# Block of vocabulary-routed experts, two mixture layers and masked context attention

A Trainium2 kernel in raw Bass, and a series of changes to it. Each change is traced through the code, then its result is given.

The kernel runs a first expert layer chosen by token id, a group-limited mixture layer, masked attention over a context, and a second mixture layer, with a normalisation before each and the sums added back into `x`. Many products are formed as three float32r matmuls: the scalar engine rounds an operand into a `_hi` buffer, the vector or GpSimd engine writes the remainder into a `_lo` buffer, and the tensor engine accumulates in `ps`. The expert weights of the two mixture layers pass through the two slots of `w_raw`, which the sync engine refills by DMA, and from there into the two slots of `w_hi` and `w_lo`. Banks 0 to 3 of `ps` hold hidden, gate and up products, attention scores and transposed exponentials; banks 4 to 7 are `y_bank`, for sums, other transposes and logits. Every order between engines comes from counting semaphores, mostly one increment per unit, half or group.

## The inputs

The reference program's inputs, by name, type and shape:

~~~text
x: float32 [4, 256, 256]
itok_BxS_13_99985: int32 [4, 256]
ctx_2048: float32 [4, 256, 256]
mask_BxS2_bk0: bool [4, 256]
L0_ffn_gate_w: float32 [32, 256]
L0_ffn_w11: float32 [32, 128, 256]
L0_ffn_w33: float32 [32, 128, 256]
L0_ffn_w22: float32 [32, 256, 128]
L0_ffn_sw1: float32 [256, 256]
L0_ffn_sw2: float32 [256, 256]
L0_ffn_sw3: float32 [256, 256]
L1_ffn_router_w: float32 [256, 8]
L1_ffn_gate_up_w: float32 [8, 256, 256]
L1_ffn_down_w: float32 [8, 128, 256]
L1_ffn_shared_gate_w: float32 [256, 128]
L1_ffn_shared_up_w: float32 [256, 128]
L1_ffn_shared_down_w: float32 [128, 256]
~~~

## The kernel

This version passes the check below. Parts that the changes do not touch are left out, as marked.

~~~python
from contextlib import ExitStack
import concourse.bass as bass
from concourse import mybir
P = 128
F32 = mybir.dt.float32
F32R = mybir.dt.float32r
I32 = mybir.dt.int32
U32 = mybir.dt.uint32
U8 = mybir.dt.uint8
ALU = mybir.AluOpType
ACT = mybir.ActivationFunctionType
AX_X = mybir.AxisListType.X
EPS = 1e-5
VOCAB = 12500
ROUTE_SCALE = 2.5
GROUPS, TOP_GROUPS, TOP_K0, TOP_K1 = 8, 4, 6, 2
MASKED = 1e30
WARM_UP = 18
def block_kernel(nc, x_in, tok_in, ctx_in, ctxT_in, mask_in, gate0_in, w0_in, gate1_in, w1_in, out):
    B, S, D = x_in.shape
    T = B * S
    NT = T // P
    HW = T // 2
    TH = NT // 2
    NP = NT // 2
    C = D // P
    NEX, M = ctx_in.shape[:2]
    FC = M // P
    NA = NEX * FC
    U = [w0_in.shape[0], w1_in.shape[0]]
    E = [gate0_in.shape[2], gate1_in.shape[2]]
    SH = [U[0] - E[0], U[1] - E[1]]
    BK = [1, 3]
    GU = 4 * P
    WC = GU + D
    PER_EXPERT = VOCAB // NEX
    W = [w0_in, w1_in]
    assert HW == 512 and C == 2 and FC == 2 and S == 2 * P
    assert U[0] % 2 == 0 and U[1] % 2 == 1 and SH == [2, 1]
    cT_dram = [nc.dram_tensor(f"coef{l}_dram", (P, NT * 32), F32, kind="Internal").ap() for l in range(2)]
    with ExitStack() as stack:
        def sb(name, shape, dt=F32):
            return stack.enter_context(nc.sbuf_tensor(name, shape, dt))
        def sem(name):
            return stack.enter_context(nc.semaphore(name))
        ps = stack.enter_context(nc.psum_tensor("ps", [P, 8, HW], F32))
        def gate_bank(b):
            return ps[:, 2 * b, :]
        def up_bank(b):
            return ps[:, 2 * b + 1, :]
        def y_bank(c, h):
            return ps[:, 4 + 2 * c + h, :]
        def half(h):
            return slice(HW * h, HW * h + HW)
# ... lines 55 to 106 left out
        e_eq = sb("e_eq", [P, NT, E[1], TOP_K1])
        e_w = sb("e_w", [P, NT, E[1], TOP_K1])
        mask_w = sb("mask_w", [P, B, M // 4], I32)
        mask_f = sb("mask_f", [P, B, M])
        mask_big = sb("mask_big", [P, B, M])
        valid = sb("valid", [P, B])
        negsc = sb("negsc", [P, NT, M])
        negmax = sb("negmax", [P, NT])
        esum = sb("esum", [P, NT])
        erec = sb("erec", [P, NT])
        escale = sb("escale", [P, NT])
        ex = yT[:, :, :].rearrange("p c n -> p (c n)").rearrange("p (t m) -> p t m", m=M)
        exT = sb("exT", [P, NT, FC, P])
# ... lines 120 to 155 left out
        logits_done = [sem(f"logits_done{l}") for l in range(2)]
        scores_done = [sem(f"scores_done{l}") for l in range(2)]
        route = [sem(f"route_step{l}") for l in range(2)]
        probs_done, iota_done = sem("probs_done"), sem("iota_f_done")
        ctrn_done = [sem(f"ctrn_done{l}") for l in range(2)]
        c_stored = [sem(f"c_stored{l}") for l in range(2)]
        s_done, sc_done = sem("s_done"), sem("sc_done")
        e_done, eT_done, eT_copied, pv_done = sem("e_done"), sem("eT_done"), sem("eT_copied"), sem("pv_done")
        rec_done, escale_done = sem("rec_done"), sem("escale_done")
        stored = sem("stored")
        x_v = x_in.rearrange("b s d -> (b s) d").rearrange("(t p) d -> p t d", p=P)
        out_v = out.rearrange("b s d -> (b s) d").rearrange("(t p) d -> p t d", p=P)
        UNIT_FIRST = [(0, 0), (0, 1), (1, 0), (1, 1)]
        HALF_FIRST = [(0, 0), (1, 0), (0, 1), (1, 1)]
# ... lines 170 to 173 left out
        def _(sp):
            def load_x(p):
                sp.dma_start(x[:, 2 * p:2 * p + 2, :], x_v[:, 2 * p:2 * p + 2, :]).then_inc(x_loaded[p], 16)
            def load_ctxT(e):
                sp.dma_start(ctxT_sb[:, e, :, :], ctxT_in[e].rearrange("(c p) m -> p c m", p=P))\
                  .then_inc(ctxT_loaded[e], 16)
            def load_w(l, n, s):
                sp.dma_start(w_raw[:, s, :], W[l][n, :, :]).then_inc(w_loaded[l][s], 16)
            def load_w_again(l, n, s):
                sp.wait_ge(wgu_lo[l], n - 1)
                sp.wait_ge(wdn_lo[l], n - 1)
                load_w(l, n, s)
            def load_c_row(l, n, s):
                rows = cT_dram[l].rearrange("(q e) x -> e q x", q=4)
                sp.dma_start(coef[:, s, :, :], rows[n - SH[l], :, :].partition_broadcast(P))\
                  .then_inc(c_loaded[l][s], 16)
            def load_c(l, n, s):
                sp.wait_ge(act_done[l + 1], 2 * n - 2)
                load_c_row(l, n, s)
            def store_c(l):
                sp.wait_ge(ctrn_done[l], 2 - l)
                sp.dma_start(cT_dram[l], ctrn[l][:, :, :].rearrange("p t j -> p (t j)")).then_inc(c_stored[l], 16)
                sp.wait_ge(c_stored[l], 16)
            load_x(0)
            load_x(1)
            load_ctxT(0)
            load_x(2)
            load_x(3)
            sp.dma_start(tok[:, :], tok_in.partition_broadcast(P)).then_inc(tok_loaded, 16)
            for e in range(1, NEX):
                load_ctxT(e)
            load_w(0, 0, 0)
            load_w(0, 1, 1)
            sp.dma_start(gate[0][:, :, :], gate0_in).then_inc(gates_loaded, 16)
            sp.dma_start(gate[1][:, :, :], gate1_in).then_inc(gates_loaded, 16)
            sp.dma_start(ctx_sb[:, :, :, :], ctx_in.rearrange("b (c p) d -> p b c d", p=P)).then_inc(ctx_loaded, 16)
            sp.dma_start(mask_w[:, :, :], mask_in.partition_broadcast(P)).then_inc(mask_loaded, 16)
            load_w_again(0, 2, 0)
            load_w_again(0, 3, 1)
            store_c(0)
            load_c(0, 2, 0)
            load_c(0, 3, 1)
            with sp.Fori(2, U[0] // 2) as i:
                for s in range(2):
                    load_w_again(0, 2 * i + s, s)
                    load_c(0, 2 * i + s, s)
            sp.wait_ge(wgu_lo[0], U[0])
            sp.wait_ge(wdn_lo[0], U[0])
            load_w(1, 0, 0)
            load_w(1, 1, 1)
            load_w_again(1, 2, 0)
            load_w_again(1, 3, 1)
            store_c(1)
            sp.wait_ge(act_done[1], 2 * U[0])
            load_c_row(1, 1, 1)
            load_c(1, 2, 0)
            load_c(1, 3, 1)
            with sp.Fori(2, U[1] // 2) as i:
                for s in range(2):
                    load_w_again(1, 2 * i + s, s)
                    load_c(1, 2 * i + s, s)
            load_w_again(1, U[1] - 1, 0)
            load_c(1, U[1] - 1, 0)
            for p in range(NP):
                sp.wait_ge(x_new[4], p + 1)
                sp.dma_start(out_v[:, 2 * p:2 * p + 2, :], x[:, 2 * p:2 * p + 2, :]).then_inc(stored, 16)
            sp.wait_ge(stored, 16 * NP)
        @block.gpsimd
        def _(pool):
            pool.memset(neghalf[:, :], -0.5).then_inc(neghalf_ready, 1)
            pool.memset(ident[:, :], 0.0).then_inc(ident_zero, 1)
            pool.wait_ge(ident_zero, 1)
            pool.affine_select(out=ident[:, :], in_=ident[:, :], compare_op=ALU.not_equal, fill=1.0,
# ... lines 247 to 249 left out
            def inverse_std(k, p):
                r = slice(2 * p, 2 * p + 2)
                pool.wait_ge(mv_done[k], 2 * p + 2)
                pool.tensor_scalar(veps[:, r], meanvar[:, r, 1], EPS, None, ALU.add).then_inc(ve_done[k], 1)
                pool.wait_ge(ve_done[k], p + 1)
                pool.tensor_tensor(rstd[:, r], veps[:, r], neghalf[:, :], ALU.pow).then_inc(rs_done[k], 1)
                pool.wait_ge(rs_done[k], p + 1)
                t = 2 * p + 1
                pool.tensor_scalar(shift[:, t:t + 1], meanvar[:, t, 0:1], rstd[:, t:t + 1], -1.0,
                                   ALU.mult, ALU.mult).then_inc(sh_done[k], 1)
            def split_act(j, g, b, s, h, read):
                pool.wait_ge(act_hi_done[j], g + 1)
                if read is not None:
                    pool.wait_ge(down_done[j], read)
                pool.tensor_tensor(act_lo[:, s, h, :], act[:, b, :], act_hi[:, s, h, :].bitcast(F32),
                                   ALU.subtract).then_inc(act_lo_done[j], 1)
            def split_a(g):
                split_act(0, g, g % 2, g // 2 % 2, g % 2, g - 3 if g >= 4 else None)
            for p in range(NP):
                inverse_std(0, p)
            for g in range(NA + 5):
                split_a(g)
            inverse_std(1, 0)
            inverse_std(1, 1)
# ... lines 274 to 300 left out
        def _(a):
            def round_gate_up(l, q, s, reuse=True):
                a.wait_ge(w_loaded[l][s], 16 * q + 16)
                if reuse:
                    a.wait_ge(gu_done[l + 1], 4 * q + 2 * s - 2)
                a.activation(w_hi[:, s, 0:GU], w_raw[:, s, 0:GU], ACT.Copy).then_inc(wgu_hi[l], 1)
            def round_down(l, q, s, reuse=True):
                if reuse:
                    a.wait_ge(down_done[l + 1], 4 * q + 2 * s - 2)
                a.activation(w_hi[:, s, GU:WC], w_raw[:, s, GU:WC], ACT.Copy).then_inc(wdn_hi[l], 1)
            def evac_y(k, j, downs, h):
                a.wait_ge(down_done[j], downs)
                for c in range(C):
                    a.activation(yT[:, c, half(h)], y_bank(c, h), ACT.Copy).then_inc(y_evac[k], 1)
            def norm_odd(k, p):
                t = 2 * p + 1
                a.wait_ge(sh_done[k], p + 1)
                a.activation(hn[:, t, :], x[:, t, :], ACT.Identity, bias=shift[:, t:t + 1],
                             scale=rstd[:, t:t + 1]).then_inc(h_odd[k], 1)
            def turned_hi(k, h):
                a.wait_ge(h_turned[k], h + 1)
                for c in range(C):
                    a.activation(hT_hi[:, c, half(h)], y_bank(c, h), ACT.Copy).then_inc(hi_done[k], 1)
            def turned_whole(k, h):
                a.wait_ge(h_turned[k], h + 1)
                for c in range(C):
                    a.activation(hT[:, c, half(h)], y_bank(c, h), ACT.Copy).then_inc(hT_done[k], 1)
            def turned_both(k, h):
                turned_whole(k, h)
                rounded(k, h)
# ... lines 331 to 338 left out
            def silu_gate(j, g, b, fresh=False):
                a.wait_ge(gate_done[j], g + 1)
                silu(j, g, b, gate_bank(b), fresh)
            def silu_gated(g, b):
                a.wait_ge(gated_done, g - 2 * SH[1] + 1)
                silu(2, g, b, gated[:, b, :])
            def round_act(j, g, b, n, s, h, reuse=True):
                a.wait_ge(act_done[j], g + 1)
                if reuse:
                    a.wait_ge(down_done[j], 2 * n + h - 3)
                a.activation(act_hi[:, s, h, :], act[:, b, :], ACT.Copy).then_inc(act_hi_done[j], 1)
# ... lines 350 to 387 left out
            def round_ctxT(e):
                a.wait_ge(ctxT_loaded[e], 16)
                a.activation(ctxT_hi[:, e, :, :], ctxT_sb[:, e, :, :], ACT.Copy).then_inc(ctx_hi_done, 1)
            a.wait_ge(neghalf_ready, 1)
            a.activation(warm[:, :], neghalf[:, :], ACT.Silu)
            norm_odd(0, 0)
            round_ctxT(0)
            norm_odd(0, 1)
            turned_hi(0, 0)
            norm_odd(0, 2)
            norm_odd(0, 3)
            def silu_a(g):
                a.wait_ge(gu_done[0], g + 1)
                silu(0, g, g % 2, ps[:, g % 4, :], fresh=(g < 2))
            def round_a(g):
                a.wait_ge(act_done[0], g + 1)
                if g >= 4:
                    a.wait_ge(down_done[0], g - 3)
                a.activation(act_hi[:, g // 2 % 2, g % 2, :], act[:, g % 2, :], ACT.Copy).then_inc(act_hi_done[0], 1)
            def sigmoid_scores(h):
                a.wait_ge(logits_done[0], h + 1)
# ... lines 409 to 411 left out
            for g in range(NA + 4):
                silu_a(g)
                if g % 2 == 0 and g // 2 + 1 < NEX:
                    round_ctxT(g // 2 + 1)
                if g >= 1:
                    round_a(g - 1)
                if g == 0:
                    turned_hi(0, 1)
                if g == 6:
                    round_gate_up(0, 0, 0, False)
                    round_down(0, 0, 0, False)
                if g == 8:
                    round_gate_up(0, 0, 1, False)
                    round_down(0, 0, 1, False)
            round_a(NA + 3)
            evac_y(1, 0, NA, 0)
            silu_a(NA + 4)
            round_a(NA + 4)
            silu_a(NA + 5)
            round_a(NA + 5)
            silu_a(NA + 6)
            norm_odd(1, 0)
            norm_odd(1, 1)
            turned_whole(1, 0)
            silu_a(NA + 7)
            round_a(NA + 6)
            rounded(1, 0)
            round_a(NA + 7)
            sigmoid_scores(0)
            evac_y(1, 0, 2 * NA, 1)
            silu_gate(1, 0, 0, fresh=True)
            silu_gate(1, 1, 1, fresh=True)
            round_act(1, 0, 0, 0, 0, 0, False)
            norm_odd(1, 2)
            norm_odd(1, 3)
            round_act(1, 1, 1, 1, 1, 0, False)
            turned_both(1, 1)
            sigmoid_scores(1)
            silu_gate(1, 2, 0)
            round_act(1, 2, 0, 0, 0, 1, False)
            silu_gate(1, 3, 1)
# ... lines 453 to 455 left out
            with a.Fori(1, U[0] // 2 - 1) as q:
                for s in range(2):
                    step(0, q, s)
            tail(0)
            for i in range(NT + 2):
                if i < NT:
                    a.wait_ge(sc_done, i + 1)
                    a.activation(ex[:, i, :], negsc[:, i, :], ACT.Exp, bias=negmax[:, i:i + 1], scale=-1.0,
                                 accum_out=esum[:, i:i + 1]).then_inc(e_done, 1)
                if i == 0:
                    norm_odd(2, 2)
                    norm_odd(2, 3)
                if i >= 1 and i - 1 < NT:
                    t = i - 1
# ... lines 470 to 472 left out
                if i == 1:
                    turned_whole(2, 1)
                if i == 3:
                    round_gate_up(1, 0, 0, False)
                    round_down(1, 0, 0, False)
                    round_gate_up(1, 0, 1, False)
                    round_down(1, 0, 1, False)
                if i in (5, 7, 9):
                    norm_odd(3, (i - 5) // 2)
                if i == 8:
                    turned_both(3, 0)
            norm_odd(3, 3)
            turned_both(3, 1)
            a.wait_ge(logits_done[1], 1)
            a.activation(scores[:, :, 0:E[1]], y_bank(1, 0)[:, 0:NT * E[1]].rearrange("p (t e) -> p t e", e=E[1]),
                         ACT.Copy).then_inc(scores_done[1], 1)
            silu_gate(2, 0, 0, fresh=True)
            round_act(2, 0, 0, 0, 0, 0, False)
            a.wait_ge(route[1], NT)
            a.activation(probs[:, :, :], top_v[:, :, 0:TOP_K1], ACT.Sigmoid).then_inc(probs_done, 1)
            silu_gate(2, 1, 1, fresh=True)
            round_act(2, 1, 1, 0, 0, 1, False)
            round_gate_up(1, 1, 0)
            silu_gated(2, 0)
            silu_gated(3, 1)
            round_act(2, 2, 0, 1, 1, 0, False)
            round_act(2, 3, 1, 1, 1, 1, False)
            with a.Fori(1, (U[1] - 2) // 2) as q:
                for s in range(2):
                    step(1, q, s)
# ... lines 503 to 505 left out
        def _(v):
            v.memset(ctok[1][:, :, :], 0.0).then_inc(zeroed, 1)
            def add_pair(k, p):
                v.wait_ge(y_turned[k], p + 1)
                v.tensor_tensor(x[:, 2 * p:2 * p + 2, :], x[:, 2 * p:2 * p + 2, :],
                                y_bank(p % 2, p // 2).rearrange("p (t d) -> p t d", d=D),
                                ALU.add).then_inc(x_new[k], 1)
            def moments(k, p):
                for t in (2 * p, 2 * p + 1):
                    if k == 0:
                        v.wait_ge(x_loaded[p], 16)
                    else:
                        v.wait_ge(x_new[k], t + 1 if k == 3 else p + 1)
                    v.bn_stats(stats[:, t, :], x[:, t, :]).then_inc(st_done[k], 1)
                for t in (2 * p, 2 * p + 1):
                    v.wait_ge(st_done[k], t + 1)
                    v.bn_aggr(meanvar[:, t, :], stats[:, t, :]).then_inc(mv_done[k], 1)
            def norm_even(k, p):
                t = 2 * p
                v.wait_ge(rs_done[k], p + 1)
                v.tensor_scalar(hn[:, t, :], x[:, t, :], meanvar[:, t, 0:1], rstd[:, t:t + 1],
                                ALU.subtract, ALU.mult).then_inc(h_even[k], 1)
            def turned_lo(k, h):
                for c in range(C):
                    v.wait_ge(hi_done[k], 2 * h + c + 1)
                    v.tensor_tensor(hT_lo[:, c, half(h)], y_bank(c, h) if k == 0 else hT[:, c, half(h)],
                                    hT_hi[:, c, half(h)].bitcast(F32),
                                    ALU.subtract).then_inc(lo_done[k], 1)
            def rest_gate_up(l, n, s):
                v.wait_ge(wgu_hi[l], n + 1)
                v.tensor_tensor(w_lo[:, s, 0:GU], w_raw[:, s, 0:GU], w_hi[:, s, 0:GU].bitcast(F32),
                                ALU.subtract).then_inc(wgu_lo[l], 1)
            def rest_down(l, n, s):
                v.wait_ge(wdn_hi[l], n + 1)
                v.tensor_tensor(w_lo[:, s, GU:WC], w_raw[:, s, GU:WC], w_hi[:, s, GU:WC].bitcast(F32),
                                ALU.subtract).then_inc(wdn_lo[l], 1)
            def plain(j, g, b, fresh=False):
                v.wait_ge(sil_done[j], g + 1)
                v.wait_ge(gu_done[j], g + 1)
                if not fresh:
                    v.wait_ge(act_lo_done[j], g - 1)
                v.tensor_tensor(act[:, b, :], sil[:, b, :], up_bank(b), ALU.mult).then_inc(act_done[j], 1)
# ... lines 548 to 565 left out
            def routed(l, groups):
                if l == 1:
                    for i, (g, q, s, h) in enumerate(groups):
                        v.wait_ge(c_loaded[1][s], 16 * q + 16 * s)
                        times_prob(g, i, s, h)
                for i, (g, q, s, h) in enumerate(groups):
                    times_up(l + 1, g, i, up_bank(i))
                for i, (g, q, s, h) in enumerate(groups):
                    if l == 0:
                        v.wait_ge(c_loaded[0][s], 16 * q)
                    times_coef(l, g, i, s, h)
# ... lines 577 to 615 left out
            norm_even(0, 2)
            norm_even(0, 3)
            v.wait_ge(tok_loaded, 16)
            for h in range(2):
                v.tensor_scalar(ge1[:, half(h)], tok[:, half(h)], float(PER_EXPERT), None, ALU.is_ge)\
                 .then_inc(ge_done, 1)
                v.wait_ge(ge_done, 3 * h + 1)
                v.scalar_tensor_tensor(ge2[:, half(h)], tok[:, half(h)], float(2 * PER_EXPERT), ge1[:, half(h)],
                                       ALU.is_ge, ALU.add).then_inc(ge_done, 1)
                v.wait_ge(ge_done, 3 * h + 2)
                v.scalar_tensor_tensor(eid[:, half(h)], tok[:, half(h)], float(3 * PER_EXPERT), ge2[:, half(h)],
                                       ALU.is_ge, ALU.add).then_inc(ge_done, 1)
            v.wait_ge(ge_done, 6)
            def masked(g):
                b, n, h = g % 2, g % NA, g // NA
                times_up(0, g, b, ps[:, g % 4, :])
                v.wait_ge(prod_done[0], g + 1)
                if g >= 2:
                    v.wait_ge(act_lo_done[0], g - 1)
                v.scalar_tensor_tensor(act[:, b, :], eid[:, half(h)], float(n // FC), prod[:, b, :],
                                       ALU.is_equal, ALU.mult).then_inc(act_done[0], 1)
            STEPS = 8 + 4 * TH + 9
            K = TOP_K0 - 1
            three = [P, TH, E[0]]
            def route_groups(h):
                r, at = slice(TH * h, TH * h + TH), STEPS * h
                v.wait_ge(scores_done[0], h + 1)
                v.tensor_reduce(gmax[:, r, :], scores[:, r, :].rearrange("p t (g j) -> p t g j", g=GROUPS), AX_X,
                                ALU.max).then_inc(route[0], 1)
                v.wait_ge(route[0], at + 1)
                for t in range(TH):
                    v.max(top_v[:, TH * h + t, :], gmax[:, TH * h + t, :]).then_inc(route[0], 1)
                for t in range(TH):
                    v.wait_ge(route[0], at + 2 + t)
                    v.max_index(top_i[:, TH * h + t, :], top_v[:, TH * h + t, :],
                                gmax[:, TH * h + t, :]).then_inc(route[0], 1)
                at += 1 + 2 * TH
                v.wait_ge(route[0], at)
                v.tensor_copy(top_f[:, r, :], top_i[:, r, :]).then_inc(route[0], 1)
                v.wait_ge(route[0], at + 1)
                four = [P, TH, GROUPS, TOP_GROUPS]
                v.tensor_tensor(g_eq[:, r, :, :],
                                iota_f[:, 0:GROUPS].unsqueeze(1).unsqueeze(3).to_broadcast(four),
                                top_f[:, r, 0:TOP_GROUPS].unsqueeze(2).to_broadcast(four),
                                ALU.is_equal).then_inc(route[0], 1)
                v.wait_ge(route[0], at + 2)
                v.tensor_reduce(g_in[:, r, :], g_eq[:, r, :, :], AX_X, ALU.add).then_inc(route[0], 1)
                v.wait_ge(route[0], at + 3)
                four = [P, TH, GROUPS, E[0] // GROUPS]
                sc_v, si_v, ca_v = (a[:, r, :].rearrange("p t (g j) -> p t g j", g=GROUPS)
                                    for a in (scores, s_in, s_cand))
                v.tensor_tensor(si_v, sc_v, g_in[:, r, :].unsqueeze(3).to_broadcast(four),
                                ALU.mult).then_inc(route[0], 1)
                v.tensor_scalar(gmax[:, r, :], g_in[:, r, :], -1.0, None, ALU.add).then_inc(route[0], 1)
                v.wait_ge(route[0], at + 5)
                v.tensor_tensor(ca_v, si_v, gmax[:, r, :].unsqueeze(3).to_broadcast(four),
                                ALU.add).then_inc(route[0], 1)
            def route_experts(h):
                r, at = slice(TH * h, TH * h + TH), STEPS * h + 2 * TH + 7
                v.wait_ge(route[0], at)
                for t in range(TH):
                    v.max(top_v[:, TH * h + t, :], s_cand[:, TH * h + t, :]).then_inc(route[0], 1)
                for t in range(TH):
                    v.wait_ge(route[0], at + 1 + t)
                    v.max_index(top_i[:, TH * h + t, :], top_v[:, TH * h + t, :],
                                s_cand[:, TH * h + t, :]).then_inc(route[0], 1)
                v.tensor_reduce(w_sum[:, r], top_v[:, r, 0:TOP_K0], AX_X, ALU.add).then_inc(route[0], 1)
                v.tensor_tensor(at_least[:, r, :], s_cand[:, r, :], top_v[:, r, K:K + 1].to_broadcast(three),
                                ALU.is_ge).then_inc(route[0], 1)
                v.tensor_tensor(tied[:, r, :], s_cand[:, r, :], top_v[:, r, K:K + 1].to_broadcast(three),
                                ALU.is_equal).then_inc(route[0], 1)
            def route_weights(h):
                r, at = slice(TH * h, TH * h + TH), STEPS * h + 4 * TH + 7
                v.wait_ge(route[0], at + 1)
                v.reciprocal(w_rec[:, r], w_sum[:, r]).then_inc(route[0], 1)
                v.tensor_copy(top_f[:, r, :], top_i[:, r, :]).then_inc(route[0], 1)
                v.wait_ge(route[0], at + 5)
                v.tensor_tensor(behind[:, r, :], iota_f[:, :].unsqueeze(1).to_broadcast(three),
                                top_f[:, r, K:K + 1].to_broadcast(three), ALU.is_gt).then_inc(route[0], 1)
                v.scalar_tensor_tensor(s_in[:, r, :], scores[:, r, :], ROUTE_SCALE,
                                       w_rec[:, r].unsqueeze(2).to_broadcast(three), ALU.mult, ALU.mult)\
                 .then_inc(route[0], 1)
                v.wait_ge(route[0], at + 7)
                v.tensor_tensor(tied[:, r, :], tied[:, r, :], behind[:, r, :], ALU.mult).then_inc(route[0], 1)
                v.wait_ge(route[0], at + 8)
                v.tensor_tensor(at_least[:, r, :], at_least[:, r, :], tied[:, r, :],
                                ALU.subtract).then_inc(route[0], 1)
                v.wait_ge(route[0], at + 9)
                v.tensor_tensor(ctok[0][:, r, :], at_least[:, r, :], s_in[:, r, :], ALU.mult).then_inc(route[0], 1)
                v.wait_ge(route[0], at + 10)
                v.transpose(ctrn[0][:, r, :].rearrange("p t e -> p (t e)"),
                            ctok[0][:, r, :].rearrange("p t e -> p (t e)")).then_inc(ctrn_done[0], 1)
            v.wait_ge(iota_ready, 1)
            v.tensor_copy(iota_f[:, :], iota_i[:, :]).then_inc(iota_done, 1)
            for g in range(NA + 5):
                masked(g)
                if g % 2 == 0 and g // 2 + 1 < NEX:
                    rest_ctxT(g // 2 + 1)
                if g == 1:
                    turned_lo(0, 1)
                if g == 7:
                    rest_gate_up(0, 0, 0)
                    rest_down(0, 0, 0)
                if g == 9:
                    rest_gate_up(0, 1, 1)
                    rest_down(0, 1, 1)
            add_pair(1, 0)
            moments(1, 0)
            add_pair(1, 1)
            moments(1, 1)
            masked(NA + 5)
            norm_even(1, 0)
            norm_even(1, 1)
            masked(NA + 6)
            masked(NA + 7)
            turned_lo(1, 0)
            v.wait_ge(iota_done, 1)
            route_groups(0)
            add_pair(1, 2)
            moments(1, 2)
            plain(1, 0, 0, fresh=True)
            add_pair(1, 3)
            moments(1, 3)
            plain(1, 1, 1, fresh=True)
            norm_even(1, 2)
            norm_even(1, 3)
            route_experts(0)
            turned_lo(1, 1)
            route_weights(0)
            route_groups(1)
            plain(1, 2, 0)
            route_experts(1)
            plain(1, 3, 1)
            route_weights(1)
            rest_gate_up(0, 2, 0)
            v.wait_ge(mask_loaded, 16)
            v.tensor_copy(mask_f[:, :, :], mask_w[:, :, :].bitcast(U8)).then_inc(mask_ready, 1)
            v.wait_ge(mask_ready, 1)
            v.tensor_scalar(mask_big[:, :, :], mask_f[:, :, :], -1.0, MASKED, ALU.add, ALU.mult).then_inc(mask_ready, 1)
            v.tensor_reduce(valid[:, :], mask_f[:, :, :], AX_X, ALU.max).then_inc(mask_ready, 1)
            v.wait_ge(mask_ready, 3)
            with v.Fori(1, U[0] // 2 - 1) as q:
                for s in range(2):
                    step(0, q, s)
            tail(0)
            add_pair(2, 2)
            moments(2, 2)
            for i in range(NT + 4):
                if i < NT:
                    b = i // 2
                    v.wait_ge(s_done, i + 1)
                    v.tensor_tensor_reduce(out=negsc[:, i, :], in0=ps[:, i % 2, 0:M], in1=mask_big[:, b, :],
                                           scale=-float(D) ** -0.5, scalar=3e38, op0=ALU.add, op1=ALU.min,
                                           accum_out=negmax[:, i:i + 1]).then_inc(sc_done, 1)
                if i == 0:
                    add_pair(2, 3)
                    moments(2, 3)
                    norm_even(2, 2)
                if i == 1:
                    norm_even(2, 3)
                if i == 4:
                    rest_gate_up(1, 0, 0)
                    rest_down(1, 0, 0)
                    rest_gate_up(1, 1, 1)
                    rest_down(1, 1, 1)
                if i >= 3 and i - 3 < NT:
                    t = i - 3
                    p = t // 2
                    if t % 2 == 0:
                        v.wait_ge(e_done, t + 2)
                        v.reciprocal(erec[:, t:t + 2], esum[:, t:t + 2]).then_inc(rec_done, 1)
                        v.wait_ge(rec_done, p + 1)
                        v.tensor_scalar(escale[:, t:t + 2], erec[:, t:t + 2], valid[:, p:p + 1], None,
                                        ALU.mult).then_inc(escale_done, 1)
                        v.wait_ge(escale_done, p + 1)
                    v.wait_ge(pv_done, t + 1)
                    v.scalar_tensor_tensor(x[:, t, :], y_bank(t % 2, t // TH)[:, 0:D], escale[:, t:t + 1], x[:, t, :],
                                           ALU.mult, ALU.add).then_inc(x_new[3], 1)
                    if t % 2 == 1:
                        moments(3, p)
# ... lines 796 to 816 left out
            v.tensor_tensor(e_w[:, :, :, :], e_eq[:, :, :, :], probs[:, :, :].unsqueeze(2).to_broadcast(four),
                            ALU.mult).then_inc(route[1], 1)
            v.wait_ge(route[1], 2 * NT + 3)
            v.wait_ge(zeroed, 1)
            v.tensor_reduce(ctok[1][:, :, 0:E[1]], e_w[:, :, :, :], AX_X, ALU.add).then_inc(route[1], 1)
            v.wait_ge(route[1], 2 * NT + 4)
            v.transpose(ctrn[1][:, :, :].rearrange("p t e -> p (t e)"),
                        ctok[1][:, :, :].rearrange("p t e -> p (t e)")).then_inc(ctrn_done[1], 1)
            plain(2, 1, 1, fresh=True)
            rest_gate_up(1, 2, 0)
            routed(1, [(2 + h, 0, 1, h) for h in range(2)])
            with v.Fori(1, (U[1] - 2) // 2) as q:
                for s in range(2):
                    step(1, q, s)
            step(1, (U[1] - 3) // 2, 0)
            tail(1)
            add_pair(4, 2)
            add_pair(4, 3)
        @block.tensor
        def _(pe):
            def split_product(dst, w_h, w_l, m_h, m_l, start, stop):
                pe.matmul(dst, w_h, m_h, start=start, stop=False)
                pe.matmul(dst, w_h, m_l, start=False, stop=False)
                return pe.matmul(dst, w_l, m_h, start=False, stop=stop)
            def turn_sums(k, h):
                pe.wait_ge(y_evac[k], 2 * h + 2)
                for t in range(TH * h, TH * h + TH):
# ... lines 844 to 847 left out
                    if t % 2 == 1:
                        mm.then_inc(y_turned[k], 1)
            def turn_norm(k, h):
                if k in (1, 2):
                    pe.wait_ge(x_new[k], 2 * h + 2)
                elif k == 3:
                    pe.wait_ge(x_new[3], TH * h + TH)
                for t in range(TH * h, TH * h + TH):
                    if t % 2 == 0:
                        pe.wait_ge(h_even[k], t // 2 + 1)
                    else:
                        pe.wait_ge(h_odd[k], t // 2 + 1)
                    for c in range(C):
                        mm = pe.transpose(y_bank(c, h)[:, P * (t % TH):P * (t % TH) + P],
                                          hn[:, t, P * c:P * c + P], ident[:, :])
                mm.then_inc(h_turned[k], 1)
            def gate_up(l, g, b, s, h, before="routed", between=None):
                if before == "routed":
                    pe.wait_ge(prod_done[l + 1], g - 1 - 2 * SH[l])
                elif before == "shared":
                    pe.wait_ge(act_done[l + 1], g - 1)
                for o, dst in ((0, gate_bank(b)), (2 * P, up_bank(b))):
                    if o and between:
                        between()
                    for c in range(C):
                        w = slice(o + P * c, o + P * c + P)
                        mm = split_product(dst, w_hi[:, s, w], w_lo[:, s, w], hT_hi[:, c, half(h)],
                                           hT_lo[:, c, half(h)], c == 0, c == C - 1)
                    if o == 0:
                        mm.then_inc(gate_done[l + 1], 1)
                mm.then_inc(gu_done[l + 1], 1)
            def unit_up(l, n, s, before="routed"):
                pe.wait_ge(wgu_lo[l], n + 1)
                for h in range(2):
                    gate_up(l, 2 * n + h, h, s, h, before)
            def down(j, g, s, h, w_h, w_l, first=False, last=False, place=None):
                place = h if place is None else place
                pe.wait_ge(act_lo_done[j], g + 1)
                for c in range(C):
                    w = slice(P * c, P * c + P)
                    mm = split_product(y_bank(c, h), w_h[:, w], w_l[:, w], act_hi[:, s, place, :], act_lo[:, s, place, :],
                                       first, last)
                mm.then_inc(down_done[j], 1)
            def unit_down(l, n, s, first=False):
                pe.wait_ge(wdn_lo[l], n + 1)
                for h in range(2):
                    down(l + 1, 2 * n + h, s, h,
                         w_hi[:, s, GU:WC], w_lo[:, s, GU:WC], first)
# ... lines 896 to 921 left out
            def logits(h):
                pe.wait_ge(hT_done[1], 2 * h + 2)
                for t in range(TH):
                    for c in range(C):
                        at = HW * h + P * t
                        mm = pe.matmul(y_bank(1, h)[:, E[0] * t:E[0] * t + E[0]], hT[:, c, at:at + P],
                                       gate[0][:, c, :], start=(c == 0), stop=(c == C - 1))
                mm.then_inc(logits_done[0], 1)
            def logits1(h):
                pe.wait_ge(hT_done[3], 2 * h + 2)
                for t in range(TH * h, TH * h + TH):
                    for c in range(C):
                        mm = pe.matmul(y_bank(1, 0)[:, E[1] * t:E[1] * t + E[1]], hT[:, c, P * t:P * t + P],
                                       gate[1][:, c, :], start=(c == 0), stop=(c == C - 1))
                if h == 1:
                    mm.then_inc(logits_done[1], 1)
            def hidden(g):
                n, h = g % NA, g // NA
                e, f = n // FC, n % FC
                if h == 0 and f == 0:
                    pe.wait_ge(ctx_lo_done, e + 1)
                if n == 0:
                    pe.wait_ge(lo_done[0], 2 * h + 2)
                if g >= 4:
                    pe.wait_ge(prod_done[0], g - 3)
                for c in range(C):
                    w = slice(P * f, P * f + P)
                    mm = split_product(ps[:, g % 4, :], ctxT_hi[:, e, c, w], ctxT_lo[:, e, c, w],
                                       hT_hi[:, c, half(h)], hT_lo[:, c, half(h)], c == 0, c == C - 1)
                mm.then_inc(gu_done[0], 1)
            def down_a(g):
                n, h = g % NA, g // NA
                e, f = n // FC, n % FC
                down(0, g, g // 2 % 2, h, ctxT_hi[:, e, f, :], ctxT_lo[:, e, f, :], n == 0, n == NA - 1,
                     place=g % 2)
            def down_0(g, n, h):
                pe.wait_ge(wdn_lo[0], n + 1)
                if n == 0:
                    pe.wait_ge(scores_done[0], h + 1)
                down(1, g, n, h, w_hi[:, n, GU:WC], w_lo[:, n, GU:WC], n == 0)
            pe.wait_ge(ident_ready, 1)
            for _ in range(WARM_UP):
                pe.matmul(ps[:, 3, 0:P], ident[:, :], ident[:, :], start=True, stop=True)
            turn_norm(0, 0)
            hidden(0)
            hidden(1)
            turn_norm(0, 1)
            hidden(2)
            hidden(3)
            for g in range(2 * NA):
                if g + 4 < 2 * NA:
                    hidden(g + 4)
                if g == NA + 1:
                    turn_sums(1, 0)
                if g == NA + 3:
                    turn_norm(1, 0)
                down_a(g)
            pe.wait_ge(gates_loaded, 32)
            logits(0)
# ... lines 981 to 1002 left out
                    unit_down(0, 2 * q - 1 + s, 1 - s)
            tail(0)
            pe.wait_ge(ctx_loaded, 16)
            def score(t):
                pe.wait_ge(hT_done[2], 2 * (t // TH) + 2)
                if t >= 2:
                    pe.wait_ge(sc_done, t - 1)
                for c in range(C):
                    mm = pe.matmul(ps[:, t % 2, 0:M], hT[:, c, P * t:P * t + P], ctxT_sb[:, t // 2, c, :],
                                   start=(c == 0), stop=(c == C - 1))
                mm.then_inc(s_done, 1)
            def turn_exp(t):
                pe.wait_ge(e_done, t + 1)
                if t >= 2:
                    pe.wait_ge(eT_copied, t - 1)
                for c in range(FC):
                    mm = pe.transpose(ps[:, 2 + t % 2, P * c:P * c + P], ex[:, t, P * c:P * c + P], ident[:, :])
                mm.then_inc(eT_done, 1)
            def readout(t):
                pe.wait_ge(eT_copied, t + 1)
# ... lines 1023 to 1026 left out
                for c in range(FC):
                    mm = pe.matmul(y_bank(t % 2, t // TH)[:, 0:D], exT[:, t, c, :], ctx_sb[:, t // 2, c, :],
                                   start=(c == 0), stop=(c == FC - 1))
                mm.then_inc(pv_done, 1)
            score(0)
            score(1)
# ... lines 1033 to 1037 left out
                if t == 2:
                    turn_norm(2, 1)
                if t >= 3:
                    readout(t - 3)
                if t == NT:
                    turn_norm(3, 0)
            logits1(0)
            pe.wait_ge(wgu_lo[1], 1)
            pe.wait_ge(lo_done[3], 2)
            gate_up(1, 0, 0, 0, 0, before=None, between=lambda: turn_norm(3, 1))
            logits1(1)
            pe.wait_ge(lo_done[3], 4)
            gate_up(1, 1, 1, 0, 1, before=None)
            unit_up(1, 1, 1, "shared")
            pe.wait_ge(scores_done[1], 1)
            unit_down(1, 0, 0, first=True)
            with pe.Fori(1, (U[1] - 2) // 2) as q:
                for s in range(2):
                    unit_up(1, 2 * q + s, s)
                    unit_down(1, 2 * q - 1 + s, 1 - s)
# ... lines 1058 to 1060 left out
def kernel(x, itok_BxS_13_99985, ctx_2048, mask_BxS2_bk0, L0_ffn_gate_w, L0_ffn_w11, L0_ffn_w33, L0_ffn_w22,
# ... lines 1062 to 1066 left out
    def by_feature(w):
        u, d, i = w.shape
        return w.reshape(u, d // P, P, i).transpose(0, 2, 1, 3).reshape(u, P, d // P * i)
    def units(gate, up, down):
        return np.ascontiguousarray(np.concatenate([by_feature(gate), by_feature(up), down], axis=2))
    def hidden_units(w):
        return w.reshape(-1, P, w.shape[1]).transpose(0, 2, 1)
# ... lines 1074 to 1103 left out
    args = [nc.dram_tensor(k, v.shape, mybir.dt.from_np(v.dtype), kind="ExternalInput").ap()
            for k, v in arrays.items()]
    out = nc.dram_tensor("out_dram", a["x"].shape, F32, kind="ExternalOutput").ap()
# ... lines 1107 to 1110 left out
~~~

## The check

Each version is built for the chip and then run in the instruction-level simulator with its race detector on. The run must end, and the outputs must be finite and agree with the reference within bounds. A version can fail by a data race (a PSUM bank conflict among them), a semaphore race, a deadlock, NaN or inf, wrong values, a read of memory that it has not written, or a refusal by the build. The simulator fills memory that was never written with NaN and refuses most reads of bytes that still belong to an earlier tile.

## Change 1, to the kernel above

~~~diff
--- before.py
+++ after.py
@@ -777,7 +777,6 @@
                     rest_gate_up(1, 0, 0)
                     rest_down(1, 0, 0)
                     rest_gate_up(1, 1, 1)
-                    rest_down(1, 1, 1)
                 if i >= 3 and i - 3 < NT:
                     t = i - 3
                     p = t // 2
@@ -824,6 +823,7 @@
                         ctok[1][:, :, :].rearrange("p t e -> p (t e)")).then_inc(ctrn_done[1], 1)
             plain(2, 1, 1, fresh=True)
             rest_gate_up(1, 2, 0)
+            rest_down(1, 1, 1)
             routed(1, [(2 + h, 0, 1, h) for h in range(2)])
             with v.Fori(1, (U[1] - 2) // 2) as q:
                 for s in range(2):
@@ -960,8 +960,6 @@
                     pe.wait_ge(scores_done[0], h + 1)
                 down(1, g, n, h, w_hi[:, n, GU:WC], w_lo[:, n, GU:WC], n == 0)
             pe.wait_ge(ident_ready, 1)
-            for _ in range(WARM_UP):
-                pe.matmul(ps[:, 3, 0:P], ident[:, :], ident[:, :], start=True, stop=True)
             turn_norm(0, 0)
             hidden(0)
             hidden(1)
~~~

The change moves `rest_down(1, 1, 1)` from the attention loop to just after `rest_gate_up(1, 2, 0)`, and removes the warm-up matmuls on `ident`. Two things are to be checked: whether the waits on `wdn_lo[1]` in `load_w_again(1, 3, 1)` are met without work queued behind them, and whether every use of `ps[:, 3, :]` stands without the warm-up writes.

`load_w_again(1, 3, 1)` waits for 2 on `wgu_lo[1]` and `wdn_lo[1]`. `rest_gate_up(1, 1, 1)` and `rest_down(1, 0, 0)` stay at `i == 4`, so the moved call supplies the missing count, and `store_c(1)` and `load_c_row(1, 1, 1)` queue behind that wait on the sync engine. Ahead of the moved call, `rest_gate_up(1, 2, 0)` needs `round_gate_up(1, 1, 0)`: `w_loaded[1][0]` at 32 from `load_w_again(1, 2, 0)`, earlier on the sync queue, and `gu_done[2]` >= 2 from groups 0 and 1. `wdn_hi[1]` >= 2 comes from `i == 3`. `c_loaded[1][1]` >= 16 is first asked for in the `routed` call afterwards. No circle forms, and unit 3's DMA follows unit 1's last read.

The first product in `ps[:, 3, :]` is now `hidden(3)`, 512 columns on 128 partitions, with `start` true at `c == 0`. The Trainium skill's PSUM page says such a first matmul clears the bank's written bits and overwrites, so no warm-up value is needed. `gate_up` starts `up_bank(1)` the same way, and the transposes of `turn_exp` come after `hidden(3)` has replaced the bank's contents in either version. `ident_ready` still precedes `turn_norm(0, 0)`.

Verdict: it passes the check.

Result: the version passed the check.

## Change 2, to the kernel above

~~~diff
--- before.py
+++ after.py
@@ -209,31 +209,27 @@
             sp.dma_start(ctx_sb[:, :, :, :], ctx_in.rearrange("b (c p) d -> p b c d", p=P)).then_inc(ctx_loaded, 16)
             sp.dma_start(mask_w[:, :, :], mask_in.partition_broadcast(P)).then_inc(mask_loaded, 16)
             load_w_again(0, 2, 0)
-            load_w_again(0, 3, 1)
             store_c(0)
             load_c(0, 2, 0)
-            load_c(0, 3, 1)
-            with sp.Fori(2, U[0] // 2) as i:
+            with sp.Fori(0, (U[0] - 4) // 2) as i:
                 for s in range(2):
-                    load_w_again(0, 2 * i + s, s)
-                    load_c(0, 2 * i + s, s)
+                    load_w_again(0, 2 * i + 3 + s, 1 - s)
+                    load_c(0, 2 * i + 3 + s, 1 - s)
+            load_w_again(0, U[0] - 1, 1)
+            load_c(0, U[0] - 1, 1)
             sp.wait_ge(wgu_lo[0], U[0])
             sp.wait_ge(wdn_lo[0], U[0])
             load_w(1, 0, 0)
             load_w(1, 1, 1)
             load_w_again(1, 2, 0)
-            load_w_again(1, 3, 1)
             store_c(1)
             sp.wait_ge(act_done[1], 2 * U[0])
             load_c_row(1, 1, 1)
             load_c(1, 2, 0)
-            load_c(1, 3, 1)
-            with sp.Fori(2, U[1] // 2) as i:
+            with sp.Fori(0, (U[1] - 3) // 2) as i:
                 for s in range(2):
-                    load_w_again(1, 2 * i + s, s)
-                    load_c(1, 2 * i + s, s)
-            load_w_again(1, U[1] - 1, 0)
-            load_c(1, U[1] - 1, 0)
+                    load_w_again(1, 2 * i + 3 + s, 1 - s)
+                    load_c(1, 2 * i + 3 + s, 1 - s)
             for p in range(NP):
                 sp.wait_ge(x_new[4], p + 1)
                 sp.dma_start(out_v[:, 2 * p:2 * p + 2, :], x[:, 2 * p:2 * p + 2, :]).then_inc(stored, 16)
@@ -264,7 +260,7 @@
                 pool.tensor_tensor(act_lo[:, s, h, :], act[:, b, :], act_hi[:, s, h, :].bitcast(F32),
                                    ALU.subtract).then_inc(act_lo_done[j], 1)
             def split_a(g):
-                split_act(0, g, g % 2, g // 2 % 2, g % 2, g - 3 if g >= 4 else None)
+                split_act(0, g, g % 2, g % 2, g // NA, g - 1 if g % NA >= 2 else None)
             for p in range(NP):
                 inverse_std(0, p)
             for g in range(NA + 5):
@@ -824,6 +820,7 @@
                         ctok[1][:, :, :].rearrange("p t e -> p (t e)")).then_inc(ctrn_done[1], 1)
             plain(2, 1, 1, fresh=True)
             rest_gate_up(1, 2, 0)
+            rest_down(1, 1, 1)
             routed(1, [(2 + h, 0, 1, h) for h in range(2)])
             with v.Fori(1, (U[1] - 2) // 2) as q:
                 for s in range(2):
@@ -880,12 +877,11 @@
                 pe.wait_ge(wgu_lo[l], n + 1)
                 for h in range(2):
                     gate_up(l, 2 * n + h, h, s, h, before)
-            def down(j, g, s, h, w_h, w_l, first=False, last=False, place=None):
-                place = h if place is None else place
+            def down(j, g, s, h, w_h, w_l, first=False, last=False):
                 pe.wait_ge(act_lo_done[j], g + 1)
                 for c in range(C):
                     w = slice(P * c, P * c + P)
-                    mm = split_product(y_bank(c, h), w_h[:, w], w_l[:, w], act_hi[:, s, place, :], act_lo[:, s, place, :],
+                    mm = split_product(y_bank(c, h), w_h[:, w], w_l[:, w], act_hi[:, s, h, :], act_lo[:, s, h, :],
                                        first, last)
                 mm.then_inc(down_done[j], 1)
             def unit_down(l, n, s, first=False):
@@ -952,8 +948,7 @@
             def down_a(g):
                 n, h = g % NA, g // NA
                 e, f = n // FC, n % FC
-                down(0, g, g // 2 % 2, h, ctxT_hi[:, e, f, :], ctxT_lo[:, e, f, :], n == 0, n == NA - 1,
-                     place=g % 2)
+                down(0, g, n % 2, h, ctxT_hi[:, e, f, :], ctxT_lo[:, e, f, :], n == 0, n == NA - 1)
             def down_0(g, n, h):
                 pe.wait_ge(wdn_lo[0], n + 1)
                 if n == 0:
~~~

The change re-indexes the `load_w_again` and `load_c` loops, gives `split_a` and `down_a` new slot indices, drops `place` from `down`, and adds a call `rest_down(1, 1, 1)`. Two things are to be checked: whether `round_a`, `split_a` and `down_a` address the same slot of `act_hi` for each `g`, and whether `wdn_lo[1]` counts one increment per unit for its waiters.

`round_a(g)`, which the diff leaves alone, writes `act_hi[:, g // 2 % 2, g % 2, :]`. `split_a(g)` now reads `act_hi[:, g % 2, g // NA, :]`, and `down_a` uses `n % 2` and `h`. At g = 0 all three name slot (0, 0). At g = 1 the scalar engine fills (0, 1), while `split_a(1)` reads (1, 0), which no earlier `round_a` has written.

The first writer of (1, 0) is `round_a(2)`. It waits for `act_done[0]` >= 3, and its `down_done[0]` wait starts only at g = 4. `masked(2)`, behind that count, waits for `act_lo_done[0]` >= 1, which is `split_a(0)`. Nothing makes `round_a(2)` wait for `split_a(1)`, so its write of `act_hi` races with that read. The unwritten bytes, which the simulator fills with NaN, are a further fault.

`wdn_lo[1]` carries a second fault: the `rest_down(1, 1, 1)` at `i == 4` remains, so unit 1 counts twice, and the added call reads `w_raw[:, 1, GU:WC]` when the reload of unit 3 is already permitted. That follows the attention loop; the race on `act_hi` comes at the third group of the first layer.

Verdict: it fails with a data race.

Result: the version failed with a data race.

~~~text
RaceCondition: Single-core race (core 0)
WRITE(act_hi) without proper synchronization with prior op READ(act_hi) which is Pool instruction #23, but this WRITE is only synchronized with Pool instructions through #22.
Prior Instruction I-240 :  PL TensorTensor wait:S[act_hi_done0]>=2 out=[dt.float32r@act_lo_set+1024:[[2048, 128], [1, 512]]] in=[dt.float32@act_set+512:[[1024, 128], [1, 512]], dt.float32@act_hi_set+1024:[[2048, 128], [1, 512]]] op=AluOpType.subtract  update:S[act_lo_done0]++1
Current Instruction I-508 : ACT Activation wait:S[act_done0]>=3 out=[dt.float32r@act_hi_set+1024:[[2048, 128], [1, 512]]] in=[dt.float32@act_set:[[1024, 128], [1, 512]], 0, 1, 0] func=ActivationFunctionType.Copy  update:S[act_hi_done0]++1
~~~

## Change 3, to the kernel above

~~~diff
--- before.py
+++ after.py
@@ -483,6 +483,7 @@
                     turned_both(3, 0)
             norm_odd(3, 3)
             turned_both(3, 1)
+            silu_gate(2, 0, 0, fresh=True)
             a.wait_ge(logits_done[1], 1)
             a.activation(scores[:, :, 0:E[1]], y_bank(1, 0)[:, 0:NT * E[1]].rearrange("p (t e) -> p t e", e=E[1]),
                          ACT.Copy).then_inc(scores_done[1], 1)
~~~

The change adds a call `silu_gate(2, 0, 0, fresh=True)` on the scalar engine before the wait on `logits_done[1]`, with the existing call after it left in place. Two things are to be checked: whether `sil_done[2]` matches the group each waiter on it expects, and whether each write of `sil[:, 0, :]` for group 0 is ordered against the vector engine's reads of it.

`plain(j, g, b)` waits for `sil_done[j]` >= g + 1, a count that allows one `silu` per group. With two calls for group 0, `sil_done[2]` reaches 2 before `silu_gate(2, 1, 1, fresh=True)` is issued. `plain(2, 1, 1, fresh=True)` could then multiply `sil[:, 1, :]` from an older group, which would give wrong values on a chip too.

The two calls write the same `sil[:, 0, :]` and carry the same arguments. Every wait inside them therefore has the same threshold, already met before the first write, and cannot place the second write after anything that follows the first. Between them stands `a.wait_ge(logits_done[1], 1)`. On the tensor queue `logits1(1)` gives that count after waiting for `hT_done[3]` >= 4, which the scalar engine raises in `turned_both(3, 1)`, ahead of the first call. The copy into `scores` adds no wait on `sil_done[2]` or `act_done[2]`.

The second write of `sil[:, 0, :]` is thus placed by no semaphore behind the first write or behind the vector engine's read, and as the engines are deep pipelines, queue order on the scalar engine does not stand for such a wait. This data race on `sil` is met before the early count, which exists only once the second write has finished.

Verdict: it fails with a data race.

Result: the version failed with a data race.

~~~text
RaceCondition: Single-core race (core 0)
WRITE(sil) without proper synchronization with prior op WRITE(sil) which is Activation instruction #312, but this WRITE is only synchronized with Activation instructions through #309.
Prior Instruction I-850 : ACT Activation wait:S[gate_done2]>=1 out=[dt.float32@sil_set:[[1024, 128], [1, 512]]] in=[dt.float32@ps_set:[[4096, 128], [1, 512]], 0, 1, 0] func=ActivationFunctionType.Silu  update:S[sil_done2]++1
Current Instruction I-854 : ACT Activation wait:S[gate_done2]>=1 out=[dt.float32@sil_set:[[1024, 128], [1, 512]]] in=[dt.float32@ps_set:[[4096, 128], [1, 512]], 0, 1, 0] func=ActivationFunctionType.Silu  update:S[sil_done2]++1
~~~
